# A change to a kernel

A Trainium2 kernel in raw Bass. Each change is traced through the code before it is run; then its result is given, and at the end why.

## The inputs

From the reference program:

~~~python
kernel_name = 'mk_seq_postln_d1_jaxref_r4_98ecc4'
~~~

The reference program's inputs, by name, type and shape:

~~~text
L0_attn_hidden: float32 [8, 512, 512]
L0_attn_time_decay: float32 [512]
L0_attn_time_first: float32 [512]
L0_attn_time_mix_key: float32 [1, 1, 512]
L0_attn_time_mix_value: float32 [1, 1, 512]
L0_attn_time_mix_receptance: float32 [1, 1, 512]
L0_attn_Wk: float32 [512, 512]
L0_attn_Wv: float32 [512, 512]
L0_attn_Wr: float32 [512, 512]
L0_attn_Wo: float32 [512, 512]
L0_ffn_router_w: float32 [8, 512]
L0_ffn_down_w: float32 [8, 16, 512]
L0_ffn_up_w: float32 [8, 512, 16]
~~~

## The kernel

This version passes the check below. Parts that the changes do not touch are left out, as marked.

~~~python
# ... lines 1 to 3 stand in the diff
F32 = mybir.dt.float32
F32R = mybir.dt.float32r
ALU = mybir.AluOpType
ACT = mybir.ActivationFunctionType
AX = mybir.AxisListType
NB, T, H = 8, 512, 512
C = H // 128
NT = T // 128
E, I = 8, 16
EI = E * I
HD = EI + E
U = NB * C
# ... lines 16 to 22 stand in the diff
        def sb(name, shape, dt=F32):
            return ctx.enter_context(nc.sbuf_tensor(name, shape, dt))
        def bank(name, n=1):
            return ctx.enter_context(nc.psum_tensor(name, [128, 512 * n], F32))
        def sem(name):
            return ctx.enter_context(nc.semaphore(name))
        WKH, WKL = sb("WKH", [128, C, H], F32R), sb("WKL", [128, C, H], F32R)
        WVH, WVL = sb("WVH", [128, C, H], F32R), sb("WVL", [128, C, H], F32R)
        WRH, WRL = sb("WRH", [128, C, H], F32R), sb("WRL", [128, C, H], F32R)
        WO = sb("WO", [128, C, H])
        DR = sb("DR", [128, C, HD])
        UP = sb("UP", [128, H])
# ... lines 35 to 41 stand in the diff
        KT = [sb(f"KT{i}", [128, T]) for i in range(NKT)]
        KH, KL = sb("KH", [128, C, T], F32R), sb("KL", [128, C, T], F32R)
# ... lines 44 to 53 stand in the diff
        AGT = sb("AGT", [128, T])
        GS = sb("GS", [128, 3, NT * E])
        GM = sb("GM", [128, 3, NT])
        ST, MV = sb("ST", [128, NT, 6]), sb("MV", [128, NT, 2])
# ... lines 58 to 74 stand in the diff
        spare = EX[1][:, :, :].rearrange("p a t -> p (a t)")
        def step_of(t):
# ... lines 77 to 80 left out
        class Part:
            def __init__(self, k):
# ... lines 83 to 89 stand in the diff
                self.s1, self.s2 = (x[:, i, EI * lo:EI * hi] for i in range(2))
                self.gt, self.eq = (x[:, 2, o + E * E * lo:o + E * E * hi] for o in (0, 256))
# ... lines 92 to 106 stand in the diff
            n = t % NT
            o = HD * (n % 2) + (0 if t // NT == LAST else 512 * (n // 2))
            return PARTS[step_of(t)].hidden_at[:, o:o + HD]
        def up_at(t):
            b, n = divmod(t, NT)
            if b == LAST:
                return (PX[0][:, :], PX[1][:, :], PY[:, 0:512], PY[:, 512:1024])[n]
            return PX[(n + 1) % 2][:, :]
# ... lines 115 to 122 stand in the diff
        SLOTS = range(U)
        def unit(u):
            return 0 <= u < U
        def batch(b):
            return 0 <= b < NB
        @block.sync
        def _(eng):
            def load_xt(b, c):
                if b:
                    eng.wait_ge(q["kt"], 3 * C * (b - 1) + 2 * C + c + 1)
                eng.dma_start(XT[:, c, 1:T + 1], xt[b, 128 * c:128 * c + 128, :]).then_inc(q[f"xt{c}"], 16)
# ... lines 134 to 138 left out
            def store(b, n):
                eng.wait_ge(q["nrm2"], NT * b + n + 1)
                eng.dma_start(out[b, 128 * n:128 * n + 128, :], XN[b % 2][:, n, :]).then_inc(q[f"out{n}"], 16)
            def load_w(dst, src, s):
                eng.dma_start(dst[:, :, :], src.rearrange("(c p) n -> p c n", p=128)).then_inc(q[s], 16)
            eng.dma_start(VEC[:, :, :], vec).then_inc(q["vec"], 16)
# ... lines 145 to 155 left out
            for i in range(2):
                eng.wait_ge(q["lw"], i + 2)
# ... lines 158 to 172 left out
        def _(eng):
            def whole(dst, stage, u, which):
                o = slice(128 * u, 128 * u + 128)
                eng.wait_ge(q[f"ws{which}"], 16)
                for c in range(C):
# ... lines 178 to 215 stand in the diff
                if n == 0:
# ... lines 217 to 225 stand in the diff
                for c in range(C):
                    last = eng.matmul(projected_at(t), RW[(C * b + c) % NRW][:, 128 * n:128 * n + 128], WO[:, c, :],
                                      start=(c == 0), stop=(c == C - 1))
                last.then_inc(q["wo_"], 1)
            def turn(t):
                b, n = divmod(t, NT)
                if t == 0:
                    eng.wait_ge(q["idn"], 1)
# ... lines 234 to 241 left out
                for c in range(C):
                    last = eng.transpose(x_turned_at(t)[:, 128 * c:128 * c + 128],
                                         XN[b % 2][:, n, 128 * c:128 * c + 128], IDN[:, :])
                last.then_inc(q["tr"], 1)
            def hidden(t):
# ... lines 247 to 254 left out
                for c in range(C):
                    last = eng.matmul(hidden_at(t), turned_x(b)[:, c, 128 * n:128 * n + 128], DR[:, c, :],
                                      start=(c == 0), stop=(c == C - 1))
                last.then_inc(q["h"], 1)
            def ffn_turn(k):
                p = PARTS[k]
                eng.wait_ge(q["agd"], k + 1)
                if p.b == LAST:
                    eng.wait_ge(q["res"], NT * LAST + 3 + k - LAST)
                for n in range(p.n):
                    o = slice(128 * n, 128 * n + 128)
                    last = eng.transpose(p.turned_at[:, o], p.s2[:, o], IDN[:, :])
                last.then_inc(q["agt"], 1)
# ... lines 268 to 281 left out
            eng.wait_ge(q["z0"], 1)
            for _ in range(5):
                eng.matmul(PY[:, 0:512], RW[0][:, 0:128], RW[0][:, :], start=True, stop=True)
            for s in SLOTS:
# ... lines 286 to 293 stand in the diff
                            turn(t2 + n + 2)
                        hidden(t2 + n)
                if j == 3 and one:
# ... lines 297 to 304 stand in the diff
                if j == 1 and two:
                    turn(t2)
# ... lines 307 to 316 stand in the diff
                    ffn_up(t2)
                    ffn_up(t2 + 1)
            t5, t6, t7 = (NT * (LAST - i) for i in (2, 1, 0))
# ... lines 320 to 328 left out
        def _(eng):
            eng.preload_act_table_set(TABLES)
# ... lines 331 to 383 stand in the diff
            def normalise(b, n):
                eng.wait_ge(q["nm"], 2 * b + n // 2 + 1)
                act("nrm", XN[b % 2][:, n, :], XN[b % 2][:, n, :], ACT.Identity,
                    bias=NM1[:, n:n + 1], scale=RS1[:, n:n + 1])
            def squares(b, i):
                eng.wait_ge(q["mu2"], 2 * b + i + 1)
                eng.wait_ge(q["agt"], min(b + 1, LAST))
                eng.wait_ge(q["lv2"], b)
                if b == LAST:
                    eng.wait_ge(q["sq2"], NT * b)
                for n in (2 * i, 2 * i + 1):
                    act("sq2", X1T[:, n, :], XN[b % 2][:, n, :], ACT.Square, bias=MU2[:, n:n + 1],
                        accum_out=SQ[:, n:n + 1])
            def rstd2(k):
# ... lines 398 to 404 stand in the diff
            def turned(t):
                b, n = divmod(t, NT)
                eng.wait_ge(q["tr"], t + 1)
                if n == 0:
                    if b == LAST:
                        eng.wait_ge(q["lo"], 3 * C * NB)
                    else:
                        eng.wait_ge(q["agt"], b)
                act("x1t", turned_x(b)[:, :, 128 * n:128 * n + 128],
                    x_turned_at(t).rearrange("p (c t) -> p c t", c=C), ACT.Copy)
            def ffn_copy(k):
# ... lines 416 to 419 left out
                a = p.n // 2
                act("hc", p.hs.rearrange("p (a n) h -> p a (n h)", a=a),
# ... lines 422 to 440 stand in the diff
                eng.wait_ge(q["up_"], NT * min(k, LAST))
                act("agc", p.agt, p.turned_at, ACT.Copy)
            eng.wait_ge(q["vec"], 16)
            act("etd", NTD, VEC[:, 0, :], ACT.Exp)
            for i, (stage, high) in enumerate(((X1T, WKH), (XN[0], WVH), (XN[1], WRH))):
# ... lines 446 to 449 left out
                act("hw", high[:, :, :], stage[:, :, :], ACT.Copy)
                highs(0, i)
# ... lines 452 to 494 stand in the diff
                    ffn_mid(b - 2)
# ... lines 496 to 503 stand in the diff
                          (turned, t7), (turned, t7 + 1), (ffn_mid, LAST - 1), (ffn_out, LAST - 1), (ffn_copy, LAST),
                          (rstd, LAST, 1), (normalise, LAST, 2), (ffn_in, LAST), (turned, t7 + 2), (turned, t7 + 3),
# ... lines 506 to 511 left out
        def _(eng):
            def scan_max(u):
# ... lines 514 to 572 stand in the diff
                    i = C * (2 * b + which) + c
                    if i >= 2 * C + NKT:
                        eng.wait_ge(q["lo"], C * (3 * ((i - NKT) // (2 * C))) + (i - NKT) % (2 * C) + 1)
                eng.scalar_tensor_tensor(out=full(b, which, c), in0=D[:, c, :], scalar=VEC[:, 2 + which, c:c + 1],
                                         in1=XT[:, c, 0:T], op0=ALU.mult, op1=ALU.add).then_inc(q["kt"], 1)
# ... lines 578 to 580 left out
            def residual(t):
# ... lines 582 to 585 left out
                eng.tensor_tensor(xn, xn, projected_at(t), ALU.add).then_inc(q["res"], 1)
            def stats(t):
                b, n = divmod(t, NT)
                eng.wait_ge(q["res"], t + 1)
                eng.bn_stats(ST[:, n, :], XN[b % 2][:, n, :]).then_inc(q["st"], 1)
            def moments(t):
                b, n = divmod(t, NT)
                eng.wait_ge(q["st"], t + 1)
                eng.wait_ge(q["lv"], 2 * b)
                eng.bn_aggr(MV[:, n, :], ST[:, n, :]).then_inc(q["ag"], 1)
            def offsets(b, i):
# ... lines 597 to 600 left out
                eng.scalar_tensor_tensor(out=NM1[:, o], in0=MV[:, o, 0], scalar=-1.0, in1=RS1[:, o],
                                         op0=ALU.mult, op1=ALU.mult).then_inc(q["nm"], 1)
            def residual2(t):
# ... lines 604 to 610 left out
            def mean2(b, i):
# ... lines 612 to 615 left out
            def offsets2(k):
# ... lines 617 to 624 left out
            def gate_max(k):
# ... lines 626 to 628 left out
            def gate_less(k):
                p = PARTS[k]
                eng.wait_ge(q["gm"], k + 1)
                eng.tensor_tensor(p.tiled(p.gs[0]), p.hs[:, :, EI:HD], over(p.gm[0], p.n), ALU.subtract)\
                   .then_inc(q["gd"], 1)
            def gate_top(k):
# ... lines 635 to 637 left out
                gt, eq = (g.rearrange("p (n e f) -> p n e f", n=p.n, e=E) for g in (p.gt, p.eq))
                tri = TRI[:, :].rearrange("p (e f) -> p e f", e=E).unsqueeze(1).to_broadcast([128, p.n, E, E])
                def total():
                    eng.wait_ge(q["gx"], k + 1)
                    eng.tensor_reduce(p.gm[1], p.tiled(p.gs[0]), AX.X, ALU.add).then_inc(q["gs"], 1)
                def inverse():
                    eng.wait_ge(q["gs"], k + 1)
                    eng.reciprocal(p.gm[2], p.gm[1]).then_inc(q["gr"], 1)
                def weights():
# ... lines 647 to 649 left out
                def equal():
                    eng.wait_ge(q["gw"], k + 1)
                    eng.tensor_tensor(eq, pick(2), pick(3), ALU.is_equal).then_inc(q["ge"], 1)
                def greater():
                    eng.tensor_tensor(gt, pick(2), pick(3), ALU.is_gt).then_inc(q["gt"], 1)
                def earlier():
# ... lines 656 to 658 left out
                    eng.tensor_tensor(eq, eq, tri, ALU.mult).then_inc(q["gq"], 1)
                def ahead():
                    eng.wait_ge(q["gq"], k + 1)
                    eng.wait_ge(q["gt"], k + 1)
                    eng.tensor_tensor(p.gt, p.gt, p.eq, ALU.add).then_inc(q["ga"], 1)
                def rank():
                    eng.wait_ge(q["ga"], k + 1)
                    eng.tensor_reduce(p.tiled(p.gs[2]), gt, AX.X, ALU.add).then_inc(q["gk"], 1)
                def top():
                    eng.wait_ge(q["gk"], k + 1)
# ... lines 669 to 683 stand in the diff
                eng.wait_ge(q["gg"], k + 1)
                a, o = (s.rearrange("p (n i) -> p n i", i=I) for s in (p.s1, p.s2))
                eng.tensor_tensor(o, a, p.gs[2].unsqueeze(2).to_broadcast([128, p.n * E, I]), ALU.mult)\
                   .then_inc(q["agd"], 1)
            def slot(s):
# ... lines 689 to 744 stand in the diff
            scan_max(0)
            lead(0)
            mixes(0, 2)
            def low_weights(i):
                stage, high, low = stages[i]
                eng.wait_ge(q["hw"], i + 1)
                eng.tensor_tensor(low[:, :, :], stage[:, :, :], high[:, :, :].bitcast(F32), ALU.subtract)\
                   .then_inc(q["lw"], 1)
# ... lines 753 to 758 left out
                    f(*a)
            t5, t6, t7 = (NT * (LAST - i) for i in (2, 1, 0))
# ... lines 761 to 780 stand in the diff
                f(*a)
        @block.gpsimd
        def _(eng):
            def difference(b, c):
                if b == 0 and c == 0:
                    eng.wait_ge(q["cm"], 1)
                eng.wait_ge(q[f"xt{c}"], 16 * (b + 1))
                if b == 1:
                    eng.wait_ge(q["r"], 2)
                if b:
                    eng.wait_ge(q["lo"], 3 * C * (b - 1) + 2 * C + c + 1)
                eng.tensor_tensor(D[:, c, :], XT[:, c, 1:T + 1], XT[:, c, 0:T], ALU.subtract).then_inc(q["d"], 1)
            def lows(b, which, chunks=range(C)):
                hi, lo = ((KH, KL), (VH, VL), (RH, RL))[which]
                for c in chunks:
                    i = C * (3 * b + which) + c
                    eng.wait_ge(q["hi"], i + 1)
# ... lines 798 to 813 stand in the diff
                eng.tensor_scalar(xn, xn, RS1[:, n:n + 1], NM1[:, n:n + 1], ALU.mult, ALU.add)\
                   .then_inc(q["nrp"], 1)
            def normalise2(k):
# ... lines 817 to 822 left out
            eng.memset(XT[:, :, 0:1], 0.0).then_inc(q["cm"], 1)
            eng.memset(IDN[:, :], 0.0).then_inc(q["cm"], 1)
            eng.wait_ge(q["cm"], 2)
            eng.affine_select(out=IDN[:, :], in_=IDN[:, :], compare_op=ALU.not_equal, fill=1.0, base=0,
                              pattern=[[-1, 128]], channel_multiplier=1).then_inc(q["idn"], 1)
            for c in range(C):
                difference(0, c)
            lows(0, 0)
            lows(0, 1)
# ... lines 832 to 840 stand in the diff
                if j == 1 and batch(b - 3):
# ... lines 842 to 859 stand in the diff
def kernel(L0_attn_hidden, L0_attn_time_decay, L0_attn_time_first, L0_attn_time_mix_key,
           L0_attn_time_mix_value, L0_attn_time_mix_receptance, L0_attn_Wk, L0_attn_Wv, L0_attn_Wr,
# ... lines 862 to 889 left out
~~~

## The check

Each version is built for the chip and then run in the instruction-level simulator with its race detector on. The run must end, and the outputs must be finite and agree with the reference within bounds. A version can fail by a data race, a semaphore race, a deadlock, NaN or inf, wrong values, a read of memory that it has not written, or a refusal by the build. The simulator fills memory that was never written with NaN and refuses most reads of bytes that still belong to an earlier tile.

## Change 1, to the kernel above

~~~diff
--- before.py
+++ after.py
@@ -1,3 +1,4 @@
+import math
 from contextlib import ExitStack
 import concourse.bass as bass
 from concourse import mybir
@@ -16,7 +17,12 @@
 NEG = -1e38
 EPS = 1e-5
 NKT = 3
-NRW = 7
+NRW = 9
+LEAD = 24.0
+TAIL = 60.0
+MID = 20.0
+E_TAIL = math.exp(-TAIL)
+E_BACK = math.exp(MID - TAIL)
 TABLES = "natural_log_exp_and_others"
 def rwkv_moe_postln(nc, x, xt, vec, wk, wv, wr, wo, dr, up, tri, out):
     with ExitStack() as ctx:
@@ -35,7 +41,7 @@
         IDN = sb("IDN", [128, 128])
         TRI = sb("TRI", [128, E * E])
         VEC = sb("VEC", [128, 5, C])
-        CST = sb("CST", [128, 6, C])
+        CST = sb("CST", [128, 4, C])
         XT = sb("XT", [128, C, T + 1])
         XN = [sb(f"XN{i}", [128, NT, H]) for i in range(2)]
         D = sb("D", [128, C, T])
@@ -44,10 +50,10 @@
         VH, VL = sb("VH", [128, C, T], F32R), sb("VL", [128, C, T], F32R)
         RH, RL = sb("RH", [128, C, T], F32R), sb("RL", [128, C, T], F32R)
         M = sb("M", [128, T + 1])
-        EX = [sb(f"EX{i}", [128, 4, T]) for i in range(2)]
+        EX = [sb(f"EX{i}", [128, 2, T]) for i in range(2)]
         NUM, DEN = sb("NUM", [128, T + 1]), sb("DEN", [128, T + 1])
-        TT = [sb(f"TT{i}", [128, T]) for i in range(2)]
-        NN = [sb(f"NN{i}", [128, T]) for i in range(2)]
+        NU, DQ = sb("NU", [128, T]), sb("DQ", [128, T])
+        SCR = sb("SCR", [128, C, T])
         RW = [sb(f"RW{i}", [128, T]) for i in range(NRW)]
         X1T = sb("X1T", [128, C, T])
         HS = sb("HS", [128, NT, HD])
@@ -58,17 +64,16 @@
         SUM, SQ, MU2 = sb("SUM", [128, NT]), sb("SQ", [128, NT]), sb("MU2", [128, NT])
         LV1, RS1, NM1 = sb("LV1", [128, NT]), sb("RS1", [128, NT]), sb("NM1", [128, NT])
         LV2, RS2, NM2 = sb("LV2", [128, NT]), sb("RS2", [128, NT]), sb("NM2", [128, NT])
-        PK, PR = bank("PK"), bank("PR")
-        PV = [bank("PV0"), bank("PV1")]
+        PK = [bank("PK0"), bank("PK1")]
+        PV, PR = bank("PV"), bank("PR")
         PY = bank("PY", 2)
         PX = [bank("PX0"), bank("PX1")]
-        TD, TF, NTD, CC, NCC = (CST[:, i, :] for i in range(5))
-        ONE, EPC = CST[:, 5, 0:1], CST[:, 5, 1:2]
+        TD, NTD, CC, QB = (CST[:, i, :] for i in range(4))
         def full(b, which, c):
             if which == 2:
                 return D[:, c, :]
             if b == 0:
-                return (TT + NN)[c][:, :] if which else EX[1][:, c, :]
+                return RW[1 + c][:, :] if which else SCR[:, c, :]
             return KT[(C * (2 * b + which) + c) % NKT][:, :]
         LAST = NB - 1
         STEPS = [(b, 0, NT) for b in range(LAST)] + [(LAST, 0, NT // 2), (LAST, NT // 2, NT)]
@@ -83,7 +88,7 @@
                 self.b, lo, hi = STEPS[k]
                 self.tiles, self.n = range(lo, hi), hi - lo
                 tail = self.b == LAST
-                x = EX[0] if tail else X1T
+                x = SCR if tail else X1T
                 hs = spare[:, 0:NT * HD].rearrange("p (n h) -> p n h", n=NT) if tail else HS
                 gs = spare[:, 640:736].rearrange("p (i e) -> p i e", i=3) if tail else GS
                 gm = spare[:, 768:780].rearrange("p (i n) -> p i n", i=3) if tail else GM
@@ -92,15 +97,15 @@
                 self.hs = hs[:, lo:hi, :]
                 self.gs = [gs[:, i, E * lo:E * hi] for i in range(3)]
                 self.gm = [gm[:, i, lo:hi] for i in range(3)]
-                self.agt = (TT[0] if tail else AGT)[:, 128 * lo:128 * hi]
-                self.hidden_at = (PK, PR)[lo // 2] if tail else PY
-                self.turned_at = (PV[lo // 2] if tail else PX[0])[:, 0:128 * (hi - lo)]
+                self.agt = (DQ if tail else AGT)[:, 128 * lo:128 * hi]
+                self.hidden_at = (PK[0], PR)[lo // 2] if tail else PY
+                self.turned_at = ((PV, PK[1])[lo // 2] if tail else PX[0])[:, 0:128 * (hi - lo)]
             def tiled(self, a):
                 return a.rearrange("p (n h) -> p n h", n=self.n)
         PARTS = [Part(k) for k in range(len(STEPS))]
         def projected_at(t):
             b, n = divmod(t, NT)
-            return (PK, PR, PV[0], PV[1])[n][:, :] if b == LAST else PY[:, 512 * (t % 2):512 * (t % 2) + 512]
+            return (PK[0], PR, PV, PK[1])[n][:, :] if b == LAST else PY[:, 512 * (t % 2):512 * (t % 2) + 512]
         def x_turned_at(t):
             return PY[:, 512 * (t % 2):512 * (t % 2) + 512] if t // NT == LAST else PX[t % 2][:, :]
         def hidden_at(t):
@@ -115,8 +120,8 @@
         def sems(names):
             return {n: sem("s_" + n) for n in names.split()}
         q = sems("vec ws0 ws1 ws2 wo dr up tri out0 out1 out2 out3 xt0 xt1 xt2 xt3 xn0 xn1 xn2 xn3 xm0 xm1 xm2 xm3 "
-                 "cst cm idn etd td cc hw lw z0 z1 "
-                 "d kt hi lo k v r m w rl ex1 ex2 den p dd num a bb c e ab n t g ln q f rw "
+                 "cm idn etd td cc hw lw z0 "
+                 "d kt hi lo k v r kc vc rc m w rl eb ea eq den p num bb c e rr t g ln f rw "
                  "wo_ res st ag lv rs nm nrm nrp tr x1t h hc gx gm gd gr gs gw gt ge gq ga gk gg "
                  "sa se sl sn sq sg sh agd agt agc up_ res2 mu2 sq2 lv2 rs2 nm2 nrm2")
         block = ctx.enter_context(nc.Block())
@@ -178,38 +183,37 @@
                     eng.wait_ge(q["kt"], C * which + c + 1)
                     last = eng.matmul(dst[:, :], stage[:, c, o], full(0, which, c), start=(c == 0), stop=(c == C - 1))
                 return last
-            def split(dst, weights, high, low, u, which):
+            def split(dst, weights, high, low, u, which, freed):
                 b, j = divmod(u, C)
                 o = slice(128 * j, 128 * j + 128)
                 wh, wl = weights
                 first = j == 0 if b else u == 1 + which // 2
                 if first and b == 0:
                     eng.wait_ge(q["hw"], which + 1)
-                if first:
-                    eng.wait_ge(q["hi"], C * (3 * b + which + 1))
-                for c in range(C):
-                    eng.matmul(dst[:, :], wh[:, c, o], high[:, c, :], start=(c == 0), stop=False)
-                if first and b == 0:
                     eng.wait_ge(q["lw"], which + 1)
                 for c in range(C):
+                    if first:
+                        eng.wait_ge(q["hi"], C * (3 * b + which) + c + 1)
+                    eng.matmul(dst[:, :], wh[:, c, o], high[:, c, :], start=(c == 0), stop=False)
                     eng.matmul(dst[:, :], wl[:, c, o], high[:, c, :], start=False, stop=False)
-                if first:
-                    eng.wait_ge(q["lo"], C * (3 * b + which + 1))
-                for c in range(C):
+                    if first:
+                        eng.wait_ge(q["lo"], C * (3 * b + which) + c + 1)
                     last = eng.matmul(dst[:, :], wh[:, c, o], low[:, c, :], start=False, stop=(c == C - 1))
+                    if j == C - 1 and c < C - 1:
+                        last.then_inc(q[freed], 1)
                 return last
             def key(u):
-                eng.wait_ge(q["rl"], 4 * u)
-                last = split(PK, (WKH, WKL), KH, KL, u, 0) if u else whole(PK, X1T, u, 0)
+                if u >= 2:
+                    eng.wait_ge(q["num"], u - 1)
+                last = split(PK[u % 2], (WKH, WKL), KH, KL, u, 0, "kc") if u else whole(PK[0], X1T, u, 0)
                 last.then_inc(q["k"], 1)
             def value(u):
-                if u >= 2:
-                    eng.wait_ge(q["c"], u - 1)
-                last = split(PV[u % 2], (WVH, WVL), VH, VL, u, 1) if u else whole(PV[0], XN[0], u, 1)
+                eng.wait_ge(q["c"], u)
+                last = split(PV, (WVH, WVL), VH, VL, u, 1, "vc") if u else whole(PV, XN[0], u, 1)
                 last.then_inc(q["v"], 1)
             def rec(u):
-                eng.wait_ge(q["n"], u)
-                last = split(PR, (WRH, WRL), RH, RL, u, 2) if u > 1 else whole(PR, XN[1], u, 2)
+                eng.wait_ge(q["rw"], u)
+                last = split(PR, (WRH, WRL), RH, RL, u, 2, "rc") if u > 1 else whole(PR, XN[1], u, 2)
                 last.then_inc(q["r"], 1)
             def project(t):
                 b, n = divmod(t, NT)
@@ -217,9 +221,7 @@
                     eng.wait_ge(q["rw"], C * (b + 1))
                     if b == 0:
                         eng.wait_ge(q["wo"], 16)
-                if b == LAST:
-                    eng.wait_ge(q["c"], U)
-                elif n == 0:
+                if n == 0 and b < LAST:
                     eng.wait_ge(q["hc"], b)
                 elif n >= 2:
                     eng.wait_ge(q["res"], t - 1)
@@ -286,8 +288,7 @@
                 b, j = divmod(s, C)
                 t1, t2, t3 = (NT * (b - i) for i in (1, 2, 3))
                 one, two, three = (batch(b - i) for i in (1, 2, 3))
-                if unit(s):
-                    key(s)
+                key(s)
                 if j == 2 and two:
                     for n in range(NT):
                         if n < 2:
@@ -297,8 +298,9 @@
                     project(t1 + 1)
                 if j == 1 and two:
                     project(t2 + 3)
-                if unit(s):
-                    value(s)
+                if j == 0 and two:
+                    project(t2 + 2)
+                value(s)
                 if j == 0 and three:
                     ffn_up(t3 + 2)
                     ffn_up(t3 + 3)
@@ -307,10 +309,7 @@
                     turn(t2 + 1)
                 if j == 3 and two:
                     ffn_turn(b - 2)
-                if j == 0 and two:
-                    project(t2 + 2)
-                if unit(s):
-                    rec(s)
+                rec(s)
                 if j == 2 and one:
                     project(t1)
                 if j == 3 and two:
@@ -331,53 +330,49 @@
             def act(s, *a, **k):
                 eng.activation(*a, **k).then_inc(q[s], 1)
             def decay_gates(u):
-                j, w, ex = u % C, PK[:, :], EX[u % 2]
+                j, w, ex = u % C, PK[u % 2], EX[u % 2]
                 eng.wait_ge(q["w"], u + 1)
                 if u >= 2:
-                    eng.wait_ge(q["a"], u - 1)
-                    eng.wait_ge(q["g"], u - 1)
+                    eng.wait_ge(q["num"], u - 1)
+                    eng.wait_ge(q["bb"], u - 1)
+                    eng.wait_ge(q["e"], u - 1)
                 if u == 0:
                     eng.wait_ge(q["cc"], 2)
-                act("rl", ex[:, 0, :], w, ACT.Relu, bias=NCC[:, j:j + 1])
-                act("rl", ex[:, 1, :], w, ACT.Relu, bias=CC[:, j:j + 1], scale=-1.0)
-                act("rl", ex[:, 2, :], w, ACT.Relu)
-                act("rl", ex[:, 3, :], w, ACT.Relu, scale=-1.0)
+                act("rl", ex[:, 0, :], w[:, :], ACT.Relu, scale=-1.0)
+                act("rl", ex[:, 1, :], w[:, :], ACT.Relu, bias=QB[:, j:j + 1], scale=-1.0)
+                act("rl", w[:, :], w[:, :], ACT.Relu)
             def decay_exps(u):
-                ex = EX[u % 2]
-                eng.wait_ge(q["rl"], 4 * u + 2)
-                act("ex1", ex[:, 0:2, :], ex[:, 0:2, :], ACT.Exp, scale=-1.0)
-                eng.wait_ge(q["rl"], 4 * u + 4)
-                act("ex2", ex[:, 2:4, :], ex[:, 2:4, :], ACT.Exp, scale=-1.0)
+                w, ex = PK[u % 2], EX[u % 2]
+                eng.wait_ge(q["rl"], 3 * u + 1)
+                act("eb", ex[:, 0, :], ex[:, 0, :], ACT.Exp, scale=-1.0)
+                eng.wait_ge(q["rl"], 3 * u + 3)
+                act("ea", w[:, :], w[:, :], ACT.Exp, scale=-1.0)
+                act("eq", ex[:, 1, :], ex[:, 1, :], ACT.Exp, bias=LEAD, scale=-1.0)
             def receptance(u):
                 eng.wait_ge(q["r"], u + 1)
-                if u < 2:
-                    eng.wait_ge(q["lo"], 2 * C)
-                if u >= 2:
-                    eng.wait_ge(q["q"], u - 1)
-                act("ab", TT[u % 2][:, :], PR[:, :], ACT.Abs)
-                if u >= 2:
-                    eng.wait_ge(q["rw"], u - 1)
-                act("n", NN[u % 2][:, :], PR[:, :], ACT.Relu, scale=-1.0)
-                eng.wait_ge(q["ab"], u + 1)
-                act("t", TT[u % 2][:, :], TT[u % 2][:, :], ACT.Exp, scale=-1.0)
+                act("rr", PR[:, :], PR[:, :], ACT.Relu, bias=TAIL)
+                eng.wait_ge(q["rr"], u + 1)
+                act("t", PR[:, :], PR[:, :], ACT.Exp, scale=-1.0)
             def log_g(u):
                 eng.wait_ge(q["g"], u + 1)
-                act("ln", TT[u % 2][:, :], TT[u % 2][:, :], ACT.Ln)
+                act("ln", PR[:, :], PR[:, :], ACT.Ln, scale=math.exp(MID))
             def factor(u):
-                eng.wait_ge(q["q"], u + 1)
-                act("f", NN[u % 2][:, :], NN[u % 2][:, :], ACT.Exp, scale=-1.0)
+                eng.wait_ge(q["ln"], u + 1)
+                act("f", PR[:, :], PR[:, :], ACT.Exp, scale=-1.0)
             def highs(b, which, chunks=range(C)):
-                high, free = ((KH, "k"), (VH, "v"), (RH, "r"))[which]
+                high, done, freed = ((KH, "k", "kc"), (VH, "v", "vc"), (RH, "r", "rc"))[which]
                 for c in chunks:
                     i = C * (3 * b + which) + c
                     eng.wait_ge(q["kt"], i + 1)
-                    if c == 0:
-                        eng.wait_ge(q[free], C * b)
+                    if b and c < C - 1:
+                        eng.wait_ge(q[freed], (C - 1) * (b - 1) + c + 1)
+                    elif b:
+                        eng.wait_ge(q[done], C * b)
                     act("hi", high[:, c, :], full(b, which, c), ACT.Copy)
             def rstd(b, i):
                 o = slice(2 * i, 2 * i + 2)
                 eng.wait_ge(q["ag"], NT * b + 2 * i + 2)
-                act("lv", LV1[:, o], MV[:, o, 1], ACT.Ln, bias=EPC)
+                act("lv", LV1[:, o], MV[:, o, 1], ACT.Ln, bias=EPS)
                 eng.wait_ge(q["lv"], 2 * b + i + 1)
                 eng.wait_ge(q["nrp"], NT // 2 * b)
                 act("rs", RS1[:, o], LV1[:, o], ACT.Exp, scale=-0.5)
@@ -398,7 +393,7 @@
                 p = PARTS[k]
                 o = slice(p.tiles[0], p.tiles[-1] + 1)
                 eng.wait_ge(q["sq2"], NT * p.b + p.tiles[-1] + 1)
-                act("lv2", LV2[:, o], SQ[:, o], ACT.Ln, bias=EPC, scale=1.0 / H)
+                act("lv2", LV2[:, o], SQ[:, o], ACT.Ln, bias=EPS, scale=1.0 / H)
                 eng.wait_ge(q["lv2"], k + 1)
                 eng.wait_ge(q["nrm2"], NT * p.b)
                 act("rs2", RS2[:, o], LV2[:, o], ACT.Exp, scale=-0.5)
@@ -422,19 +417,18 @@
                     p.hidden_at[:, 0:512 * a].rearrange("p (a h) -> p a h", a=a)[:, :, 0:2 * HD], ACT.Copy)
             def ffn_in(k):
                 p = PARTS[k]
-                hid = p.hs[:, :, 0:EI]
                 eng.wait_ge(q["hc"], k + 1)
-                act("sa", p.tiled(p.s1), hid, ACT.Abs)
-                act("sn", p.tiled(p.s2), hid, ACT.Relu, scale=-1.0)
+                act("sa", p.tiled(p.s1), p.hs[:, :, 0:EI], ACT.Relu, bias=TAIL)
+                eng.wait_ge(q["gd"], k + 1)
+                act("gx", p.gs[0], p.gs[0], ACT.Exp)
                 eng.wait_ge(q["sa"], k + 1)
                 act("se", p.s1, p.s1, ACT.Exp, scale=-1.0)
-                eng.wait_ge(q["gd"], k + 1)
-                act("gx", p.gs[0], p.gs[0], ACT.Exp)
+            def ffn_mid(k):
+                p = PARTS[k]
                 eng.wait_ge(q["se"], k + 1)
-                act("sl", p.s1, p.s1, ACT.Ln, bias=ONE)
-            def ffn_mid(k):
-                eng.wait_ge(q["sq"], k + 1)
-                act("sg", PARTS[k].s1, PARTS[k].s1, ACT.Exp, scale=-1.0)
+                act("sl", p.s1, p.s1, ACT.Ln, bias=E_BACK, scale=math.exp(MID))
+                eng.wait_ge(q["sl"], k + 1)
+                act("sg", p.s1, p.s1, ACT.Exp, scale=-1.0)
             def ffn_out(k):
                 p = PARTS[k]
                 eng.wait_ge(q["agt"], k + 1)
@@ -452,43 +446,41 @@
             for s in SLOTS:
                 b, j = divmod(s, C)
                 one, two, three = (batch(b - i) for i in (1, 2, 3))
-                if unit(s - 2):
-                    log_g(s - 2)
+                t2 = NT * (b - 2)
+                if unit(s - 1):
+                    log_g(s - 1)
                 if j == 2 and two:
-                    turned(NT * (b - 2) + 2)
-                    turned(NT * (b - 2) + 3)
+                    turned(t2 + 2)
+                    turned(t2 + 3)
                 if j == 1 and three:
                     rstd2(b - 3)
                 if j == 1 and two:
                     rstd(b - 2, 0)
+                    normalise(b - 2, 0)
                 if unit(s - 1):
-                    receptance(s - 1)
-                if j == 1 and two:
-                    normalise(b - 2, 0)
-                if unit(s - 2):
-                    factor(s - 2)
-                if j == 0 and b and batch(b):
+                    factor(s - 1)
+                if j == 0 and b:
                     highs(b, 2)
                 if j == 2 and two:
                     ffn_copy(b - 2)
                 if j == 3 and batch(b + 1):
                     highs(b + 1, 0, range(3))
-                if s and unit(s):
+                if s:
                     decay_gates(s)
+                    decay_exps(s)
+                receptance(s)
                 if j == 2 and two:
                     ffn_in(b - 2)
                 if j == 3 and batch(b + 1):
                     highs(b + 1, 0, range(3, C))
                 if j == 3 and two:
                     ffn_out(b - 2)
-                if s and unit(s):
-                    decay_exps(s)
                 if j == 0 and three:
                     squares(b - 3, 0)
                     squares(b - 3, 1)
                 if j == 1 and two:
-                    turned(NT * (b - 2))
-                    turned(NT * (b - 2) + 1)
+                    turned(t2)
+                    turned(t2 + 1)
                     rstd(b - 2, 1)
                     normalise(b - 2, 2)
                 if j == 2 and two:
@@ -496,8 +488,8 @@
                 if j == 3 and batch(b + 1):
                     highs(b + 1, 1)
             t6, t7 = NT * (LAST - 1), NT * LAST
-            for f, *a in ((log_g, U - 2), (receptance, U - 1), (factor, U - 2), (squares, LAST - 2, 0),
-                          (log_g, U - 1), (rstd, LAST - 1, 0), (factor, U - 1), (squares, LAST - 2, 1),
+            for f, *a in ((log_g, U - 1), (factor, U - 1), (squares, LAST - 2, 0),
+                          (rstd, LAST - 1, 0), (squares, LAST - 2, 1),
                           (rstd2, LAST - 2), (normalise, LAST - 1, 0), (turned, t6), (turned, t6 + 1),
                           (rstd, LAST - 1, 1), (normalise, LAST - 1, 2), (turned, t6 + 2), (turned, t6 + 3),
                           (rstd, LAST, 0), (ffn_copy, LAST - 1), (ffn_in, LAST - 1), (normalise, LAST, 0),
@@ -514,59 +506,53 @@
                 j = u % C
                 eng.wait_ge(q["k"], u + 1)
                 eng.wait_ge(q["w"], u)
-                eng.tensor_tensor_scan(M[:, 1:T + 1], TD[:, j:j + 1].to_broadcast([128, T]), PK[:, :], NEG,
+                eng.tensor_tensor_scan(M[:, 1:T + 1], TD[:, j:j + 1].to_broadcast([128, T]), PK[u % 2][:, :], NEG,
                                        ALU.add, ALU.max).then_inc(q["m"], 1)
             def lead(u):
-                j = u % C
+                j, pk = u % C, PK[u % 2]
                 eng.wait_ge(q["m"], u + 1)
-                eng.scalar_tensor_tensor(out=PK[:, :], in0=PK[:, :], scalar=VEC[:, 1, j:j + 1],
+                eng.scalar_tensor_tensor(out=pk[:, :], in0=pk[:, :], scalar=NTD[:, j:j + 1],
                                          in1=M[:, 0:T], op0=ALU.add, op1=ALU.subtract).then_inc(q["w"], 1)
             def scan_den(u):
-                ex = EX[u % 2]
-                eng.wait_ge(q["ex1"], u + 1)
+                eng.wait_ge(q["eb"], u + 1)
+                eng.wait_ge(q["ea"], u + 1)
                 eng.wait_ge(q["e"], u)
-                eng.tensor_tensor_scan(DEN[:, 1:T + 1], ex[:, 0, :], ex[:, 1, :], 0.0, ALU.mult, ALU.add)\
+                eng.tensor_tensor_scan(DEN[:, 1:T + 1], PK[u % 2][:, :], EX[u % 2][:, 0, :], 0.0, ALU.mult, ALU.add)\
                    .then_inc(q["den"], 1)
             def value_kept(u):
-                ex = EX[u % 2]
+                b = EX[u % 2][:, 0, :]
                 eng.wait_ge(q["v"], u + 1)
                 eng.wait_ge(q["den"], u + 1)
-                eng.tensor_tensor(ex[:, 1, :], ex[:, 1, :], PV[u % 2][:, :], ALU.mult).then_inc(q["p"], 1)
+                eng.tensor_tensor(b, b, PV[:, :], ALU.mult).then_inc(q["p"], 1)
             def value_now(u):
-                pv = PV[u % 2]
-                eng.wait_ge(q["ex2"], u + 1)
-                eng.tensor_tensor(pv[:, :], EX[u % 2][:, 3, :], pv[:, :], ALU.mult).then_inc(q["bb"], 1)
-            def past_den(u):
-                eng.wait_ge(q["den"], u + 1)
-                eng.wait_ge(q["ex2"], u + 1)
-                eng.tensor_tensor(DEN[:, 0:T], EX[u % 2][:, 2, :], DEN[:, 0:T], ALU.mult).then_inc(q["dd"], 1)
+                eng.wait_ge(q["eq"], u + 1)
+                eng.wait_ge(q["p"], u + 1)
+                eng.tensor_tensor(PV[:, :], EX[u % 2][:, 1, :], PV[:, :], ALU.mult).then_inc(q["bb"], 1)
             def scan_num(u):
-                ex = EX[u % 2]
+                eng.wait_ge(q["p"], u + 1)
+                eng.wait_ge(q["c"], u)
+                eng.tensor_tensor_scan(NUM[:, 1:T + 1], PK[u % 2][:, :], EX[u % 2][:, 0, :], 0.0, ALU.mult, ALU.add)\
+                   .then_inc(q["num"], 1)
+            def numerator(u):
+                eng.wait_ge(q["num"], u + 1)
+                eng.wait_ge(q["bb"], u + 1)
                 eng.wait_ge(q["rw"], u)
-                eng.memset(NUM[:, 0:1], 0.0).then_inc(q["z1"], 1)
-                eng.wait_ge(q["p"], u + 1)
-                eng.tensor_tensor_scan(NUM[:, 1:T + 1], ex[:, 0, :], ex[:, 1, :], 0.0, ALU.mult, ALU.add)\
-                   .then_inc(q["num"], 1)
-            def past_num(u):
-                eng.wait_ge(q["num"], u + 1)
-                eng.wait_ge(q["z1"], u + 1)
-                eng.tensor_tensor(NUM[:, 0:T], EX[u % 2][:, 2, :], NUM[:, 0:T], ALU.mult).then_inc(q["a"], 1)
-            def numerator(u):
-                eng.wait_ge(q["a"], u + 1)
-                eng.wait_ge(q["bb"], u + 1)
-                eng.tensor_tensor(NUM[:, 0:T], NUM[:, 0:T], PV[u % 2][:, :], ALU.add).then_inc(q["c"], 1)
+                eng.tensor_tensor(NU[:, :], NUM[:, 0:T], PV[:, :], ALU.add).then_inc(q["c"], 1)
             def gate(u):
                 eng.wait_ge(q["e"], u + 1)
                 eng.wait_ge(q["t"], u + 1)
-                eng.scalar_tensor_tensor(out=TT[u % 2][:, :], in0=TT[u % 2][:, :], scalar=1.0, in1=EX[u % 2][:, 3, :],
+                eng.scalar_tensor_tensor(out=PR[:, :], in0=PR[:, :], scalar=E_TAIL, in1=DQ[:, :],
                                          op0=ALU.add, op1=ALU.mult).then_inc(q["g"], 1)
             def weigh(u):
                 b, j = divmod(u, C)
                 eng.wait_ge(q["f"], u + 1)
                 eng.wait_ge(q["c"], u + 1)
+                if u == 0:
+                    eng.wait_ge(q["lo"], 2 * C)
                 if u >= NRW:
                     eng.wait_ge(q["wo_"], NT * ((u - NRW) // C + 1))
-                eng.tensor_tensor(RW[u % NRW][:, :], NUM[:, 0:T], NN[u % 2][:, :], ALU.mult).then_inc(q["rw"], 1)
+                eng.scalar_tensor_tensor(out=RW[u % NRW][:, :], in0=NU[:, :], scalar=E_BACK, in1=PR[:, :],
+                                         op0=ALU.mult, op1=ALU.mult).then_inc(q["rw"], 1)
             def mix(b, which, c):
                 eng.wait_ge(q["d"], C * b + c + 1)
                 if which < 2:
@@ -669,15 +655,11 @@
                     eng.scalar_tensor_tensor(out=p.gs[2], in0=p.gs[2], scalar=2.0, in1=p.gs[1],
                                              op0=ALU.is_lt, op1=ALU.mult).then_inc(q["gg"], 1)
                 return [(f,) for f in (total, inverse, weights, equal, greater, earlier, ahead, rank, top)]
-            def silu_log(k):
-                p = PARTS[k]
-                eng.wait_ge(q["sl"], k + 1)
-                eng.wait_ge(q["sn"], k + 1)
-                eng.tensor_tensor(p.s1, p.s1, p.s2, ALU.add).then_inc(q["sq"], 1)
             def silu(k):
                 p = PARTS[k]
                 eng.wait_ge(q["sg"], k + 1)
-                eng.tensor_tensor(p.tiled(p.s1), p.tiled(p.s1), p.hs[:, :, 0:EI], ALU.mult).then_inc(q["sh"], 1)
+                eng.scalar_tensor_tensor(out=p.tiled(p.s1), in0=p.tiled(p.s1), scalar=E_BACK, in1=p.hs[:, :, 0:EI],
+                                         op0=ALU.mult, op1=ALU.mult).then_inc(q["sh"], 1)
             def silu_gate(k):
                 p = PARTS[k]
                 eng.wait_ge(q["sh"], k + 1)
@@ -689,56 +671,42 @@
                 b, j = divmod(s, C)
                 t1, t2, t3 = (NT * (b - i) for i in (1, 2, 3))
                 top, two, three = batch(b - 1), batch(b - 2), batch(b - 3)
-                def now(*fs):
-                    return [(f, s) for f in fs if s and unit(s)]
-                def past(*fs):
-                    return [(f, s - 1) for f in fs if unit(s - 1)]
                 def when(ok, *steps):
                     return list(steps) if ok else []
                 def mixed(a, which, *cs):
                     return [(mix, a, which, c) for c in cs if a and batch(a)]
-                weight = [(weigh, s - 2)] if unit(s - 2) else []
+                head = [(scan_max, s), (lead, s)] if s else []
+                weight = [(weigh, s - 1)] if s else []
+                body = [(scan_den, s), (value_kept, s), (scan_num, s), (value_now, s), (numerator, s)]
+                last = [(gate, s)]
                 if j == 0:
-                    return (when(three, (residual2, t3), (residual2, t3 + 1), (mean2, b - 3, 0))
-                            + past(scan_den) + mixed(b, 2, 0) + now(scan_max, lead)
-                            + mixed(b, 2, 1) + past(value_kept) + mixed(b, 2, 2) + past(past_den, value_now)
-                            + mixed(b, 2, 3) + weight + past(scan_num) + when(two, (residual, t2 + 1)) + past(past_num)
-                            + when(three, (residual2, t3 + 2)) + past(numerator)
-                            + when(three, (residual2, t3 + 3)) + past(gate)
-                            + when(three, (mean2, b - 3, 1)))
+                    return (mixed(b, 2, 0, 1) + head + weight + mixed(b, 2, 2, 3)
+                            + when(three, (residual2, t3), (residual2, t3 + 1), (mean2, b - 3, 0)) + body
+                            + when(two, (residual, t2 + 1)) + last
+                            + when(three, (residual2, t3 + 2), (residual2, t3 + 3), (mean2, b - 3, 1)))
                 if j == 1:
-                    return (when(two, (stats, t2), (stats, t2 + 1), (moments, t2), (moments, t2 + 1)) + past(scan_den)
-                            + when(two, (residual, t2 + 2), (offsets, b - 2, 0)) + now(scan_max, lead)
-                            + when(two, (stats, t2 + 2)) + past(value_kept) + when(three, (offsets2, b - 3))
-                            + past(past_den, value_now) + when(two, (residual, t2 + 3)) + weight + past(scan_num)
-                            + when(two, (stats, t2 + 3)) + past(past_num)
-                            + when(two, (moments, t2 + 2), (moments, t2 + 3)) + past(numerator)
-                            + when(two, (offsets, b - 2, 1)) + past(gate))
+                    return (head + weight + when(two, (stats, t2), (stats, t2 + 1), (moments, t2), (moments, t2 + 1),
+                                                 (residual, t2 + 2), (offsets, b - 2, 0)) + body
+                            + when(two, (stats, t2 + 2)) + when(three, (offsets2, b - 3))
+                            + when(two, (residual, t2 + 3), (stats, t2 + 3), (moments, t2 + 2), (moments, t2 + 3)) + last
+                            + when(two, (offsets, b - 2, 1)))
                 if j == 2:
                     gates = gate_top(b - 2) if two else []
-                    big = past(scan_num, past_num, numerator, gate) + mixed(b + 1, 0, 0, 1, 2)
-                    body = []
-                    for n in range(max(len(gates), len(big))):
-                        body += big[n:n + 1] + gates[n:n + 1]
-                    return (past(scan_den, value_kept) + now(scan_max, lead) + past(past_den, value_now) + weight
-                            + when(two, (gate_max, b - 2), (gate_less, b - 2)) + body
-                            + when(two, (silu_log, b - 2), (silu, b - 2), (silu_gate, b - 2)))
-                return (past(scan_den) + now(scan_max, lead) + past(value_kept) + when(top, (residual, t1))
-                        + past(past_den) + mixed(b + 1, 0, 3) + past(value_now) + mixed(b + 1, 1, 0) + weight
-                        + past(scan_num) + mixed(b + 1, 1, 1) + past(past_num) + mixed(b + 1, 1, 2) + past(numerator)
-                        + mixed(b + 1, 1, 3) + past(gate))
+                    return (head + weight + mixed(b + 1, 0, 0, 1, 2) + when(two, (gate_max, b - 2), (gate_less, b - 2))
+                            + body + gates + last + when(two, (silu, b - 2), (silu_gate, b - 2)))
+                return (head + weight + when(top, (residual, t1)) + mixed(b + 1, 0, 3) + mixed(b + 1, 1, 0, 1) + body
+                        + mixed(b + 1, 1, 2) + last + mixed(b + 1, 1, 3))
             eng.memset(RW[0][:, :], 0.0).then_inc(q["z0"], 1)
             eng.memset(M[:, 0:1], NEG).then_inc(q["z0"], 1)
             eng.memset(DEN[:, 0:1], 0.0).then_inc(q["z0"], 1)
-            eng.memset(ONE, 1.0).then_inc(q["z0"], 1)
-            eng.memset(EPC, EPS).then_inc(q["z0"], 1)
-            eng.wait_ge(q["z0"], 5)
+            eng.memset(NUM[:, 0:1], 0.0).then_inc(q["z0"], 1)
+            eng.wait_ge(q["z0"], 4)
             eng.wait_ge(q["etd"], 1)
             eng.tensor_scalar(TD, NTD, -1.0, None, ALU.mult).then_inc(q["td"], 1)
             eng.wait_ge(q["td"], 1)
             eng.tensor_tensor(CC, TD, VEC[:, 1, :], ALU.add).then_inc(q["cc"], 1)
             eng.wait_ge(q["cc"], 1)
-            eng.tensor_scalar(NCC, CC, -1.0, None, ALU.mult).then_inc(q["cc"], 1)
+            eng.tensor_scalar(QB, CC, -1.0, LEAD, ALU.mult, ALU.add).then_inc(q["cc"], 1)
             stages = ((X1T, WKH, WKL), (XN[0], WVH, WVL), (XN[1], WRH, WRL))
             mixes(0, 0)
             mixes(0, 1)
@@ -761,20 +729,19 @@
             def gating(k):
                 return [(gate_max, k), (gate_less, k)] + gate_top(k)
             g6, g7, g8 = gating(LAST - 1), gating(LAST), gating(LAST + 1)
-            for f, *a in ([(scan_den, U - 1), (value_kept, U - 1), (past_den, U - 1), (value_now, U - 1), (weigh, U - 2),
-                           (scan_num, U - 1), (residual2, t5), (residual, t6 + 1), (past_num, U - 1),
-                           (residual2, t5 + 1), (mean2, LAST - 2, 0), (numerator, U - 1), (gate, U - 1),
+            for f, *a in ([(residual2, t5), (weigh, U - 1), (residual, t6 + 1),
+                           (residual2, t5 + 1), (mean2, LAST - 2, 0),
                            (stats, t6), (stats, t6 + 1), (moments, t6), (moments, t6 + 1), (residual2, t5 + 2),
                            (residual2, t5 + 3), (mean2, LAST - 2, 1), (residual, t6 + 2), (offsets, LAST - 1, 0),
-                           (stats, t6 + 2), (weigh, U - 1), (offsets2, LAST - 2), (residual, t6 + 3),
+                           (stats, t6 + 2), (offsets2, LAST - 2), (residual, t6 + 3),
                            (stats, t6 + 3), (moments, t6 + 2), (moments, t6 + 3), (offsets, LAST - 1, 1),
                            (residual, t7), (stats, t7), (residual, t7 + 1), (stats, t7 + 1), (moments, t7),
-                           (moments, t7 + 1)] + [(offsets, LAST, 0)] + g6[:6] + [(silu_log, LAST - 1)] + g6[6:]
+                           (moments, t7 + 1)] + [(offsets, LAST, 0)] + g6
                           + [(residual, t7 + 2), (silu, LAST - 1), (silu_gate, LAST - 1), (stats, t7 + 2),
                              (residual, t7 + 3), (stats, t7 + 3), (moments, t7 + 2), (moments, t7 + 3), (offsets, LAST, 1)] + g7[:2]
                           + [(residual2, t6), (residual2, t6 + 1), (mean2, LAST - 1, 0)] + g7[2:6]
-                          + [(silu_log, LAST)] + g7[6:] + [(silu, LAST), (silu_gate, LAST)] + g8[:2]
-                          + [(residual2, t6 + 2), (residual2, t6 + 3), (mean2, LAST - 1, 1)] + g8[2:6] + [(silu_log, LAST + 1)] + g8[6:]
+                          + g7[6:] + [(silu, LAST), (silu_gate, LAST)] + g8[:2]
+                          + [(residual2, t6 + 2), (residual2, t6 + 3), (mean2, LAST - 1, 1)] + g8[2:]
                           + [(silu, LAST + 1), (silu_gate, LAST + 1), (offsets2, LAST - 1), (residual2, t7),
                              (residual2, t7 + 1), (mean2, LAST, 0), (residual2, t7 + 2), (residual2, t7 + 3),
                              (mean2, LAST, 1), (offsets2, LAST), (offsets2, LAST + 1)]):
@@ -798,16 +765,10 @@
                     eng.tensor_tensor(lo[:, c, :], full(b, which, c), hi[:, c, :].bitcast(F32), ALU.subtract)\
                        .then_inc(q["lo"], 1)
             def denominator(u):
-                eng.wait_ge(q["dd"], u + 1)
-                eng.wait_ge(q["ex2"], u + 1)
-                eng.wait_ge(q["bb"], u + 1)
-                e2 = EX[u % 2][:, 3, :]
-                eng.tensor_tensor(e2, DEN[:, 0:T], e2, ALU.add).then_inc(q["e"], 1)
-            def exponent(u):
-                eng.wait_ge(q["ln"], u + 1)
-                eng.wait_ge(q["n"], u + 1)
-                eng.tensor_tensor(NN[u % 2][:, :], TT[u % 2][:, :], NN[u % 2][:, :], ALU.add)\
-                   .then_inc(q["q"], 1)
+                eng.wait_ge(q["den"], u + 1)
+                eng.wait_ge(q["eq"], u + 1)
+                eng.wait_ge(q["g"], u)
+                eng.tensor_tensor(DQ[:, :], DEN[:, 0:T], EX[u % 2][:, 1, :], ALU.add).then_inc(q["e"], 1)
             def normalise(b, n):
                 xn = XN[b % 2][:, n, :]
                 eng.wait_ge(q["nm"], 2 * b + n // 2 + 1)
@@ -832,9 +793,7 @@
             lows(0, 2, range(1))
             for s in SLOTS:
                 b, j = divmod(s, C)
-                if unit(s - 2):
-                    exponent(s - 2)
-                if j == 0 and b and batch(b):
+                if j == 0 and b:
                     lows(b, 2)
                 if j == 1 and batch(b - 2):
                     normalise(b - 2, 1)
@@ -842,18 +801,20 @@
                     normalise2(b - 3)
                 if j == 3 and batch(b + 1):
                     lows(b + 1, 0)
-                if unit(s - 1):
-                    denominator(s - 1)
-                if s == 1:
+                if j == 2 and batch(b + 1):
+                    difference(b + 1, 2)
+                    difference(b + 1, 3)
+                denominator(s)
+                if s == 0:
                     lows(0, 2, range(1, C))
                 if j == 1 and batch(b - 2):
                     normalise(b - 2, 3)
-                if j in (1, 2) and batch(b + 1):
-                    difference(b + 1, 2 * j - 2)
-                    difference(b + 1, 2 * j - 1)
+                if j == 1 and batch(b + 1):
+                    difference(b + 1, 0)
+                    difference(b + 1, 1)
                 if j == 3 and batch(b + 1):
                     lows(b + 1, 1)
-            for f, *a in ((exponent, U - 2), (denominator, U - 1), (exponent, U - 1), (normalise2, LAST - 2),
+            for f, *a in ((normalise2, LAST - 2),
                           (normalise, LAST - 1, 1), (normalise, LAST - 1, 3), (normalise, LAST, 1),
                           (normalise, LAST, 3), (normalise2, LAST - 1), (normalise2, LAST), (normalise2, LAST + 1)):
                 f(*a)
~~~

### Trace

**1. The hunks in order.**
- Constants: `NRW = 9`, `LEAD`, `TAIL`, `MID`, `E_TAIL`, `E_BACK`.
- Buffers: CST has 4 rows, EX has 2 planes, `NU`, `DQ` and `SCR` are new, TT and NN are gone.
- PSUM: PK becomes two banks, PV one.
- `full(0, …)` now names `SCR` and RW[1..4]. Tail parts use `SCR`, `DQ`, PK[0], PR, PV and PK[1].
- - Semaphores: kc, vc, rc, eb, ea, eq, rr in; cst, ex1, ex2, ab, n, q, a, dd, z1 out.
- PE: `split` works chunk by chunk; key, value, rec and project get new waits; `project(t2 + 2)` moves.
- ACT: new gates, exps, receptance, FFN functions and slot order.
- DVE: WKV functions, `slot` lists and tail list rewritten.
- Pool: `denominator(s)` runs in slot s, `exponent` is gone, the differences are moved.

**2. Arithmetic.** `lead` gives w = k + NTD - M, with NTD = -TD. The decay is exp(-relu(w)) and the key weight is exp(-relu(-w)). These match the old forms, since w_old - CC = k - TD - M. With QB = 24 - CC, `eq` gives exp(24 - relu(24 - x)) = exp(min(24, x)), where x = k + u - M. At the first column M = -1e38, so x is huge, the clamp gives e^24, and numerator and denominator share it. For the gate, t = e^-60·e^-r, g = e^-60(1 + e^-r)·den, the log sees that times e^20, and f is its inverse. `E_BACK` = e^-40 restores the scale. The silu algebra is the same. The values are right and stay in fp32 range.

**3. Space and extents.** Banks: PK 2, PV 1, PR 1, PY 2, PX 2, eight in all. `spare` is 2·512 = 1024 columns and its last use ends at 780. SBUF per partition: EX shrinks by 8 KiB, TT and NN by 8 KiB. SCR adds 8 KiB, NU and DQ 4 KiB, two RW 4 KiB. The net is near zero.

**4. Are the reused start-up buffers safe?** Batch 0's value mix sits in RW[1..4]. `weigh(0)` waits for `q["lo"], 2 * C`, so the highs and lows of `which` 0 and 1 are finished, and its wait on c reaches `v` ≥ 1 through `bb` and `p`. RW[1] is written only after that. `z0` now counts four memsets and the wait is 4.

**5. Are the PSUM banks guarded?** `key(2)` rewrites PK[0] after num ≥ 1, and `scan_num(0)` is the last reader. ACT's write of w waits for `w` ≥ u+1, and `scan_den` waits for eb and ea. `value(u)` waits for c ≥ u, the last read of PV. `rec(u)` waits for rw ≥ u, the last read of PR. Between them, rr, t, g, ln and f hand PR over one at a time. These close on their own waits.

**6. Freed chunks of KH.** `kc` rises by 3 per batch, at j = 3, once for each c < 3. `highs(1, 0)` for c = 0 waits for kc ≥ 1, c = 2 for kc ≥ 3, and c = 3 for k ≥ 4. Both engines follow this count, since batch 0 also reaches `split` at u = 3.

**7. Immediate biases.** `bias=TAIL`, `bias=LEAD`, `bias=EPS` and `bias=E_BACK` are Python floats where `EPC` and `ONE` were operands. The Trainium skill's ScalarE page allows a bias as an immediate or a per-partition pointer. What the builder does with such a float is not in the printed lines. This stays a small open risk.

**8. Slot order, first trips.** In slot s DVE runs `head`, then `weigh(s - 1)`, then the rest. ACT runs `log_g(s - 1)`, then optional work, then `factor(s - 1)`. At s = 1, `log_g(0)` waits for g ≥ 1, given by `gate(0)` at the end of DVE's slot 0. `factor(0)` follows, and `weigh(0)` waits for f ≥ 1. Nothing of ACT's lies between that needs DVE's slot 1. `scan_max(1)` and `lead(1)` come before `weigh(0)` and need only k. This advances.

**9. A middle trip with batch work: s = 9, b = 2, j = 1.** Does any ACT work before `factor(8)` need DVE work after `weigh(8)`? ACT's order is:
- `log_g(8)`
- `rstd(0, 0)`, from `if j == 1 and two:`
- `normalise(0, 0)`
- `factor(8)`

`rstd(0, 0)` starts with `eng.wait_ge(q["ag"], NT * b + 2 * i + 2)`, that is ag ≥ 2. Only `moments` raises ag, and `moments(1)` brings it to 2.

DVE's list for j = 1 is `head + weight + when(two, (stats, t2), (stats, t2 + 1), (moments, t2), (moments, t2 + 1), …)`. With s = 9 that is `scan_max(9)`, `lead(9)`, `weigh(8)`, `stats(0)`, `stats(1)`, `moments(0)`, `moments(1)`. `weigh(8)` starts with `eng.wait_ge(q["f"], u + 1)`, f ≥ 9. Only ACT's `factor` raises f, once per unit, and the ninth increment is `factor(8)`.

So ACT stands at ag ≥ 2 before `factor(8)`, and DVE stands at f ≥ 9 before `moments(0)`.

**10. Is there another way out?** Could the moments have been issued earlier? For batch 0, the lists for j = 0, 2 and 3 contain no `moments`; the other ones are in the tail with t6 and t7. Could f reach 9 sooner? Slots 1 to 8 issue `factor(0)` to `factor(7)`, giving 8. Both queues are in order, as the PSUM page states for ScalarE and VectorE, and a wait holds what follows. The old code put `weigh(s - 2)` after the moments at j = 1, so it had no such cycle. Even past `rstd`, `normalise(0, 0)` needs nm from `offsets(0, 0)`, also behind `weigh(8)`. The cycle closes on every schedule.

**11. Do slots before 9 stop sooner?** At s = 8 (j = 0), ACT runs `log_g(7)`, `factor(7)`, `highs(2, 2)`, and only then the gates. `highs` waits for `kt`. DVE issues the mixes for chunks 0 and 1 before `head`, and 2 and 3 right after `weigh(7)`, whose f is already issued. Slot 8 passes, as far as the printed lines show.

**12. Tail.** `project` for the last batch now takes `elif n >= 2` and waits for res ≥ t-1. The PE tail order is left out, so this cannot be settled, and slot 9 comes far earlier.

**13. Weighing.** The arithmetic, banks and buffers hold. The float biases are a possible build risk. The certain fault is the wait cycle between ACT's `rstd(0, 0)` and DVE's `weigh(8)` in slot 9. The forecast is a deadlock there.

Verdict before the run: it deadlocks (chance of passing: 3 in 100).

### Result

The version deadlocked.

~~~text
DeadlockException: Deadlock detected!
simulate(): machine quiescent with 42 timeline(s) still parked — deadlock:
  core 0 I-101: parked on SemWait { wait: SyncWait { sync_type: semaphore, id: 133, ant_name: Some("s_kt"), wait_mode: sem_ge_imm, wait_value: Some(45), wait_reg: None }, receive_overhead_ns: 0 }
  core 0 I-2616: parked on SemWait { wait: SyncWait { sync_type: semaphore, id: 163, ant_name: Some("s_ag"), wait_mode: sem_ge_imm, wait_value: Some(2), wait_reg: None }, receive_overhead_ns: 8 }
  core 0 I-4076: parked on SemWait { wait: SyncWait { sync_type: semaphore, id: 158, ant_name: Some("s_f"), wait_mode: sem_ge_imm, wait_value: Some(9), wait_reg: None }, receive_overhead_ns: 11 }
  core 0 I-5768: parked on SemWait { wait: SyncWait { sync_type: semaphore, id: 166, ant_name: Some("s_nm"), wait_mode: sem_ge_imm, wait_value: Some(1), wait_reg: None }, receive_overhead_ns: 35 }
  core 0 I-721: parked on SemWait { wait: SyncWait { sync_type: semaphore, id: 167, ant_name: Some("s_nrm"), wait_mode: sem_ge_imm, wait_value: Some(1), wait_reg: None }, receive_overhead_ns: 29 }
[cut]
~~~

## Trying a fix

Step 9 found it: I-2616 is `rstd(0, 0)` at `s_ag` 2, I-4076 is `weigh(8)` at `s_f` 9. Issuing `factor` beside `log_g` breaks the cycle. The last batch's new `res` wait in `project` likely repeats it before the tail's turns; its four banks need none.

~~~diff
--- before.py
+++ after.py
@@ -224,5 +224,5 @@
                 if n == 0 and b < LAST:
                     eng.wait_ge(q["hc"], b)
-                elif n >= 2:
+                elif n >= 2 and b < LAST:
                     eng.wait_ge(q["res"], t - 1)
                 for c in range(C):
@@ -450,4 +450,5 @@
                 if unit(s - 1):
                     log_g(s - 1)
+                    factor(s - 1)
                 if j == 2 and two:
                     turned(t2 + 2)
@@ -458,6 +459,4 @@
                     rstd(b - 2, 0)
                     normalise(b - 2, 0)
-                if unit(s - 1):
-                    factor(s - 1)
                 if j == 0 and b:
                     highs(b, 2)
~~~

`factor(8)` needs only `log_g(8)`, so `weigh(8)` can release the moments that `rstd(0, 0)` awaits. Counts and space stay the same. In the last batch, rw at 32 already orders all four banks after their readers. Slots from 10 on and the tail have not run yet; a hidden order or race fault in a left-out line is the main risk. Passing is more likely than not. Chance of passing: 74 in 100.

The patched version passed the check.

The pass confirms that `factor(s - 1)` right after `log_g(s - 1)` cures the fault; the patched version was not run on a chip. ACT's optional work that stood between the two now comes after `factor(s - 1)`. The second hunk guessed at PE's left-out tail order: no run shows that the `res` wait of the last batch blocked anything, nor tests its removal alone. The rw ≥ 32 wait at n = 0 does order the four banks, provided that PE's tail, which is left out, issues `project(t7)` before the other three.

## Why change 1 failed

On two in-order queues, work that stands ahead of a producer must not wait, even through other waits, for work behind that producer's consumer. This follows from the code's wait order and the PSUM page's strict FIFO for ScalarE and VectorE. Before the change, DVE issued `weight` at j = 1 after the first moments and `offsets(b - 2, 0)`, which protected these lines. A chip would hang too (not run).

The trace in hindsight. The forecast was right, with the right cause. Steps 9 and 10 decided it and hold: they named both waits, counted the increments of f and excluded another source of either. Step 7's doubt about float biases at build is settled: the program was built and reached the simulator. Step 12, on PE's tail, rested on left-out lines, and the failing run stopped before the tail. The patched version ends, but it drops the `res` wait there, so its pass does not show whether that wait would have blocked. Step 11's clearance of slot 8 is borne out, since ACT and DVE are parked at waits of slot 9.

To carry over. When a software-pipelined schedule moves a consumer such as `weigh` to the front of one engine's slot, list for each optional block that stands before its producer on the other engine which semaphore it awaits, and check in the first slot where that block is active that the increment does not depend, even through other waits, on work that stands behind the moved consumer.
